# A change to a kernel

A Trainium2 kernel in Tile for eight cores. Each change is traced through the code before it is run; then its result is given, and at the end why.

## The inputs

From the reference program:

~~~python
kernel_name = 'mk_macaron_d1_jaxref_r8_440fea'
~~~

The reference program's inputs, by name, type and shape, before any split over the cores:

~~~text
L0_attn_x: bfloat16 [8, 256, 256]
L0_attn_Wq: bfloat16 [256, 256]
L0_attn_bq: bfloat16 [256]
L0_attn_Wk: bfloat16 [64, 256]
L0_attn_bk: bfloat16 [64]
L0_attn_Wv: bfloat16 [64, 256]
L0_attn_bv: bfloat16 [64]
L0_attn_Wo: bfloat16 [256, 256]
L0_attn_bo: bfloat16 [256]
L0_attn_q_gain: bfloat16 [16]
L0_ffn_router_w: bfloat16 [8, 256]
L0_ffn_gate_w: bfloat16 [8, 512, 256]
L0_ffn_up_w: bfloat16 [8, 512, 256]
L0_ffn_down_w: bfloat16 [8, 256, 512]
~~~

## The kernel

This version passes the check below. Parts that the changes do not touch are left out, as marked.

~~~python
import numpy as np
import concourse.bass as bass
import concourse.tile as tile
from concourse import mybir
from concourse.masks import make_identity
BF = mybir.dt.bfloat16
F32 = mybir.dt.float32
I32 = mybir.dt.int32
ALU = mybir.AluOpType
ACT = mybir.ActivationFunctionType
AX = mybir.AxisListType
NE, I, H, S = 8, 512, 256, 256
NH, NKV, HD = 16, 4, 16
NC = 4
LN_EPS = 1e-5
RMS_EPS = 1.1920929e-07
TOP_P = 0.9
GAIN_SAFE = 8.0
EXP_SET, SILU_SET = "natural_log_exp_and_others", "silu_and_others"
def input_shard_spec():
    all8 = ("core_a", "core_b", "hbm")
    return {
        "L0_attn_x": (all8, None, None),
        "L0_ffn_gate_w": (all8, None, None),
        "L0_ffn_up_w": (all8, None, None),
        "L0_ffn_down_w": (all8, None, None),
    }
def _rope_table():
    inv = 1.0 / 10000.0 ** (np.arange(0, HD, 2, dtype=np.float32) / HD)
    fr = np.outer(np.arange(S, dtype=np.float32), inv).astype(np.float32)
    c, s = np.cos(fr), np.sin(fr)
    return np.concatenate([c, c, s, -s], axis=1).astype(np.float32)
def _tie_table():
    t = np.zeros((128, NE, NE), np.float32)
    for e in range(NE):
        t[:, e, :e] = -1e-38
    return t.reshape(128, NE * NE)
class Buf:
    def __init__(self, plan, make, tag=None):
        self.plan, self.make, self.tag = plan, make, tag
        self._t = None
        self.writers, self.readers, self.users = [], [], 0
        self.held = False
        self.bank = None
    @property
    def t(self):
        if self._t is None:
            self._t = self.make()
        return self._t
    def __getitem__(self, k):
        return self.t[k]
class Op:
    __slots__ = ("eng", "dur", "fn", "alts", "deps", "bufs", "prio", "seq", "end", "start", "bl", "ndep", "kids", "ready", "name", "extra")
LAT = {"PE": 0.20, "ACT": 0.16, "DVE": 0.17, "POOL": 0.12, "DMA": 0.0, "SEND": 0.0, "REG": 0.0}
ORDER = ("DMA", "SEND", "REG", "PE", "DVE", "ACT", "POOL")
HOLD = 0.6
SLACK = 0.25
class Plan:
    def __init__(self, slots):
        self.ops, self.slots, self.prio, self.extra, self.slow = [], slots, 0, 0.0, 1.0
    def buf(self, make, tag=None, psum=False):
        b = Buf(self, make, tag)
        if psum:
            b.bank = ("", -1.0)
        return b
    def op(self, eng, dur, fn, r=(), w=(), after=(), hold=(), name="", extra=0.0):
        o = Op()
        o.alts = dict(zip(eng, dur)) if isinstance(eng, (list, tuple)) else None
        o.eng, o.dur = (eng[0], dur[0]) if o.alts else (eng, dur * self.slow if eng == "PE" else dur)
        o.fn, o.prio, o.seq, o.name, o.extra = fn, self.prio, len(self.ops), name, extra or self.extra
        deps = {id(a): a for a in after}
        for b in r:
            for p in b.writers:
                deps[id(p)] = p
        for b in w:
            for p in b.readers:
                deps[id(p)] = p
        o.deps = list(deps.values())
        o.bufs = list({id(b): b for b in (*r, *w, *hold)}.values())
        for b in o.bufs:
            b.users += 1
        for b in r:
            b.readers.append(o)
        for b in w:
            if b.readers:
                b.readers, b.writers = [], []
            b.writers.append(o)
        o.end = None
        self.ops.append(o)
        return o
    def run(self, warm=None, since=0.0, warm2=None, first=None, late={}, pace=0.11):
        for b in {id(b): b for o in self.ops for b in o.bufs if b.bank}.values():
            b.bank = ("", -1.0)
# ... lines 94 to 96 left out
        for o in self.ops:
            for d in o.deps:
                d.kids.append(o)
        for o in reversed(self.ops):
            o.bl = max(o.dur + max((LAT[o.eng] + k.bl for k in o.kids), default=0.0), o.extra)
        avail = {e: late.get(e, 0.0) for e in ORDER}
        pool = {e: [] for e in ORDER}
        slots = dict(self.slots)
        returns = []
        def enter(o):
            for e in o.alts or (o.eng,):
                pool[e].append(o)
        for o in self.ops:
            if o.ndep == 0:
                enter(o)
        t, done, order = 0.0, 0, []
        while done < len(self.ops):
# ... lines 114 to 117 left out
            for e in ORDER:
# ... lines 119 to 121 left out
                for o in pool[e]:
# ... lines 123 to 127 left out
                    for b in o.bufs:
                        if b.tag and not b.held:
                            need[b.tag] = need.get(b.tag, 0) + 1
                    if any(slots[k] < n for k, n in need.items()):
# ... lines 132 to 145 left out
                avail[e] = o.end
                order.append(o)
                done += 1
                progress = True
                for b in o.bufs:
                    if b.bank:
                        b.bank = (e, o.end + LAT[e])
                    if b.tag and not b.held:
                        b.held = True
                        slots[b.tag] -= 1
                    b.users -= 1
                    if b.tag and b.users == 0:
                        returns.append((o.end + LAT[e], b.tag))
                for k in o.kids:
                    lat = 0.0 if k.eng == e and e in ("PE", "DMA", "SEND") else 0.12 if k.eng == e else LAT[e] + 0.08 * (k.eng == "PE")
                    k.ready = max(k.ready, o.end + lat)
                    k.ndep -= 1
                    if k.ndep == 0:
                        enter(k)
            if not progress:
                nxt = [a for a in avail.values() if a > t + 1e-9]
                nxt += [o.ready for p in pool.values() for o in p if o.ready > t + 1e-9]
                nxt += [r[0] for r in returns if r[0] > t + 1e-9]
                nxt += [b.bank[1] for p in pool.values() for o in p for b in o.bufs if b.bank and b.bank[1] > t + 1e-9]
                assert nxt, ("plan: no op can run", slots, [(e, o.name, [b.tag for b in o.bufs if b.tag and not b.held]) for e in ORDER for o in pool[e]])
                t = min(nxt)
        if warm:
            fill, last = [], since
            if first:
                last = min(o.end for o in order if o.name == first)
                since = last
            for o in order:
# ... lines 178 to 184 left out
                for k in range(int((o.start - a - 0.1) / pace)):
                    w = Op()
                    w.eng, w.alts, w.fn, w.start, w.end, w.name, w.prio = "PE", None, warm, a + pace * k, a + pace * k + 0.066, "warm", 0
                    fill.append(w)
                last = o.end
            order = sorted(order + fill, key=lambda o: o.start)
        self.order, self.ops = order, []
        for o in order:
            o.fn(o.eng) if o.alts else o.fn()
def pe(*cols):
    return sum(max(c, 8) * 0.000513 + 0.0015 for c in cols)
def dve(n, rate=1.0):
    return 0.063 + n / 960.0 / rate
def act(n):
    return 0.055 + n / 1200.0
def pl(n):
    return 0.1 + n * 0.0022
def kernel(tc, ins, outs):
# ... lines 203 to 209 left out
    V, A, G, T = nc.vector, nc.scalar, nc.gpsimd, nc.tensor
    P = Plan({"gu": 3, "at": 4, "sg": 6, "a": 6})
# ... lines 212 to 217 left out
    ):
        cnt = [0]
        def sb(name, shape, dt=F32):
            cnt[0] += 1
            n = f"{name}_{cnt[0]}"
            return P.buf(lambda: cp.tile(shape, dt, name=n))
        def at(name, shape, dt=F32):
            return P.buf(lambda: pa.tile(shape, dt, name=name, tag="at"), "at", True)
        def gu(name, shape, dt=F32):
            return P.buf(lambda: pg.tile(shape, dt, name=name, tag="gu"), "gu", True)
        def ff(name):
            return P.buf(lambda: fp.tile([128, 4, 128], BF, name=name, tag=name), name)
        op = P.op
        def copy(n, dst, src, r, w, name="", first="DVE", rate=2):
            eng = ("DVE", "ACT") if first == "DVE" else ("ACT", "DVE")
            cost = {"DVE": dve(n, rate), "ACT": act(n)}
            op(eng, [cost[e] for e in eng],
               lambda e: V.tensor_copy(out=dst(), in_=src()) if e == "DVE" else A.copy(out=dst(), in_=src()), r=r, w=w, name=name)
# ... lines 236 to 249 left out
        def load(eng, buf, dst, src, at_us):
            eng.dma_start(out=dst, in_=src)
            arrive.append((at_us, buf))
        load(nc.sync, wg_n[0], wg_n[0][:], gv[:, 0:1], 2.2)
        load(nc.scalar, wu_n[0], wu_n[0][:], uv[:, 0:1], 2.72)
# ... lines 255 to 271 left out
        for us, buf in arrive:
            dma = op("DMA", us - last_at, lambda: None, w=[buf], after=[dma] if last_at else [])
            last_at = us
        tie = lambda: tab[:, 0:64].rearrange("p (a b) -> p a b", a=NE)
# ... lines 276 to 280 left out
        def f():
            G.memset(upper[:], 1.0)
            G.affine_select(out=upper[:], in_=upper[:], pattern=[[1, 128]], compare_op=ALU.is_gt, fill=0.0,
                            base=0, channel_multiplier=-1)
            G.iota(slot[:], pattern=[[1, 128], [0, NE]], base=1, channel_multiplier=0, allow_small_or_imprecise_dtypes=True)
        op("POOL", 2.2, f, w=[upper, slot], after=[])
        ones = sb("ones", [128, 128], BF)
        op("DVE", 0.15, lambda: V.memset(ones[:], 1.0), w=[ones])
        eps = sb("eps", [128, 1])
        op("DVE", 0.06, lambda: V.memset(eps[:], LN_EPS), w=[eps])
        act_set = [None]
        def use_set(name, after=()):
            act_set[0] = P.buf(None)
            return op("ACT", 1.3, lambda: A.preload_act_table_set(name), after=after, w=[act_set[0]], name="set")
        use_set(EXP_SET)
        mw = [sb(f"mw{c}", [128, 768], BF) for c in range(NC)]
        W = [cp.tile([128, NE, 768], BF, name=f"W{c}") for c in range(NC)]
        Wgu = [P.buf(None) for _ in range(NC)]
        Wd = [P.buf(None) for _ in range(NC)]
        every = [cp.tile([128, 8, H], BF, name=f"every{t}") for t in range(2)]
# ... lines 301 to 305 left out
        def send(dst, src, sem):
            inc = cc.remote_dma_broadcast_einops(dst, src, remote_sem=sem, repeat="R p f -> S p R f")
            waits.append((sem, inc, dst))
        def flush():
            for sem, inc, dst in waits:
                cc.wait_inc(sem, inc, acquire=[dst])
            waits.clear()
        sends = []
        def prep(c, lo, hi, sem, wbufs, us):
# ... lines 315 to 327 left out
            copy(n, lambda: mw[c][:, lo:hi], lambda: tp[:, lo // 128:hi // 128, :].rearrange("p a b -> p (a b)"), [tp], [mwb], f"mw{c}",
                 "DVE" if c == 0 else "ACT")
            sends.append(op("POOL", 0.05, lambda: send(W[c][:, :, lo:hi], mw[c][:, lo:hi], sem), r=[mwb], after=sends[-1:], name="send"))
            o = op("SEND", us, lambda: None, after=sends[-1:], w=wbufs, name="arrive")
            return o
        op("SEND", 5.1, lambda: None)
        prep(0, 0, 512, cc.sems[NC + 2], [Wgu[0]], 3.5)
        prep(0, 512, 768, cc.sems[0], [Wd[0]], 1.46)
        for c in range(1, NC):
            if c < NC - 1:
                prep(c, 0, 768, cc.sems[c], [Wgu[c], Wd[c]], 4.4)
            else:
                prep(c, 0, 512, cc.sems[c], [Wgu[c]], 2.95)
                prep(c, 512, 768, cc.sems[NC + 3], [Wd[c]], 1.46)
        arr = op("POOL", 0.0, flush, after=sends, name="flush")
        W_ready = arr
        cmask = sb("cmask", [128, 4, 128], BF)
# ... lines 345 to 349 left out
        def memsets():
# ... lines 351 to 356 left out
            for t in range(2):
# ... lines 358 to 361 left out
                G.memset(sqb[t][:], 16.0 * RMS_EPS)
        op("POOL", 5.0, memsets, w=[cmask, cmaskT, *qpad, *kpad, *vaug, *sqb], after=[arr], name="memsets")
        rwT = sb("rwT", [128, 2, 8])
        rwh, rwl = sb("rwh", [128, 2, 8], BF), sb("rwl", [128, 2, 8], BF)
        tpr = at("tpr", [128, 2, 8], BF)
        def f():
            for hc in range(2):
                T.transpose(tpr[:, hc, :], rwn[:, hc * 128:(hc + 1) * 128], ident[0:8, 0:8])
# ... lines 370 to 373 left out
        def f():
            for hc in range(2):
                T.matmul(srp[:], lhsT=ones[:], rhs=rwb[:, hc, :], start=(hc == 0), stop=(hc == 1))
        op("PE", 0.06, f, r=[ones, rwb], w=[srp], name="srp")
        op("DVE", dve(16), lambda: V.scalar_tensor_tensor(out=rwT[:], in0=srp[:].unsqueeze(1).to_broadcast([128, 2, 8]), scalar=-1.0 / H,
                                                         in1=rwb[:], op0=ALU.mult, op1=ALU.add), r=[srp, rwb], w=[rwT], name="rwT")
        def split(n, src, hi, lo, r, w):
            op("DVE", dve(n), lambda: V.tensor_copy(out=hi(), in_=src()), r=r, w=w, name="split")
            op("DVE", dve(n), lambda: V.tensor_tensor(out=lo(), in0=src(), in1=hi(), op=ALU.subtract), r=r + w, w=w, name="split")
        split(16, lambda: rwT[:], lambda: rwh[:], lambda: rwl[:], [rwT], [rwh, rwl])
        def rsqrt(n, out_, src, srcv, bias=None):
            op("ACT", 0.1 + n / 1200, lambda: A.activation(out=out_[:], in_=srcv(), func=ACT.Ln, bias=bias[:] if bias else 0.0, scale=1.0),
               r=[src, act_set[0]] + ([bias] if bias else []), w=[out_], name="ln")
            op("ACT", 0.1 + n / 1200, lambda: A.activation(out=out_[:], in_=out_[:], func=ACT.Exp, scale=-0.5), r=[out_, act_set[0]], w=[out_], name="rs")
        xns = []
        def normalise(src, srcv, mv, mvv, rs, rsv):
            xn = sb("xn", [128, H], BF)
            xns.append(op("DVE", dve(256), lambda: V.tensor_scalar(out=xn[:], in0=srcv(), scalar1=mvv(), scalar2=rsv(),
                                                                   op0=ALU.subtract, op1=ALU.mult), r=[src, mv, rs], w=[xn], name="xn"))
            return xn
        def ln_transposed(src, srcv, t):
            st, mv, rs = sb("lnst", [128, 6]), sb("lnmv", [128, 2]), sb("lnrs", [128, 1])
            op("DVE", dve(256), lambda: V.bn_stats(out=st[:], in_=srcv()), r=[src], w=[st], name="bn")
            op("DVE", 0.08, lambda: V.bn_aggr(out=mv[:], in_=st[:]), r=[st], w=[mv], name="aggr")
            rsqrt(1, rs, mv, lambda: mv[:, 1:2], eps)
            xn = normalise(src, srcv, mv, lambda: mv[:, 0:1], rs, lambda: rs[:, 0:1])
            tp = at("tpx", [128, 2, 128], BF)
            def f():
                for hc in range(2):
                    T.transpose(tp[:, hc, :], xn[:, hc * 128:(hc + 1) * 128], ident[:])
            op("PE", pe(128, 128), f, r=[xn, ident], w=[tp], name="tpx")
            xT = sb(f"xT{t}", [128, 2, 128], BF)
            copy(256, lambda: xT[:], lambda: tp[:], [tp], [xT], "xT", "ACT")
            return xT
        def router(lraw, lrawv, rs, n):
            lt, mx, pr, sm = sb("lt", [128, n, 8]), sb("rmx", [128, n]), sb("pe", [128, n, 8]), sb("sm", [128, n])
            op("DVE", dve(8 * n), lambda: V.tensor_copy(out=lt[:], in_=lrawv()), r=[lraw], w=[lt], name="lt")
            op("DVE", dve(8 * n), lambda: V.tensor_reduce(out=mx[:], in_=lt[:], axis=AX.X, op=ALU.max, negate=True), r=[lt], w=[mx], name="mx")
            lm = sb("lm", [128, n, 8])
            op("DVE", dve(8 * n), lambda: V.tensor_tensor(out=lm[:], in0=lt[:], in1=mx[:].unsqueeze(2).to_broadcast([128, n, 8]), op=ALU.add),
               r=[lt, mx], w=[lm], name="lm")
            prs = []
            for t in range(n):
                prs.append(op("ACT", 0.2, lambda t=t: A.activation(out=pr[:, t], in_=lm[:, t], func=ACT.Exp, scale=rs[:, t:t + 1]),
                              r=[lm, rs, act_set[0]], w=[pr], name="pr"))
            lgv = lambda: lt[:]
# ... lines 420 to 427 left out
            op("DVE", dve(64 * n), lambda: V.tensor_tensor(out=df[:], in0=df[:], in1=pj(), op=ALU.mult), r=[df, pr], w=[df])
            op("DVE", dve(64 * n), lambda: V.tensor_reduce(out=ex[:], in_=df[:], axis=AX.X, op=ALU.add), r=[df], w=[ex])
            op("DVE", dve(8 * n), lambda: V.tensor_reduce(out=sm[:], in_=pr[:], axis=AX.X, op=ALU.add), r=[pr], w=[sm])
            op("DVE", dve(n), lambda: V.tensor_scalar(out=thr[:], in0=sm[:], scalar1=TOP_P, scalar2=None, op0=ALU.mult), r=[sm], w=[thr])
            op("DVE", dve(n), lambda: V.reciprocal(out=rc[:], in_=sm[:]), r=[sm], w=[rc])
            keep, wq = [], []
            for t in range(n):
                k = sb("keep", [128, NE], BF)
                op("DVE", 0.08, lambda t=t, k=k: V.tensor_scalar(out=k[:], in0=ex[:, t], scalar1=thr[:, t:t + 1], scalar2=None,
                                                                op0=ALU.is_le), r=[ex, thr], w=[k])
                keep.append(k)
            late = []
            for t in range(n):
                w_ = sb("wq", [128, NE], BF)
                kp = sb("kp", [128, NE])
                def g(t=t, w_=w_, kp=kp):
                    op("DVE", 0.08, lambda: V.scalar_tensor_tensor(out=kp[:], in0=ex[:, t], scalar=thr[:, t:t + 1], in1=pr[:, t],
                                                                  op0=ALU.is_le, op1=ALU.mult), r=[ex, thr, pr], w=[kp])
                    op("DVE", 0.08, lambda: V.tensor_scalar(out=w_[:], in0=kp[:], scalar1=rc[:, t:t + 1], scalar2=0.5,
                                                           op0=ALU.mult, op1=ALU.mult), r=[kp, rc], w=[w_])
                late.append(g)
                wq.append(w_)
            return keep, wq, late, prs
        Pt = [sb(f"P{t}", [128, 128, NE], BF) for t in range(2)]
        PT = [sb(f"PT{t}", [128, NE, 128], BF) for t in range(2)]
        Pth = [[P.buf(None) for eh in range(2)] for t in range(2)]
        Pw = [sb(f"Pw{t}", [128, 128, NE], BF) for t in range(2)]
        xg = [[sb(f"xg{eh}{hc}", [128, 4, 128], BF) for hc in range(2)] for eh in range(2)]
        ysb = [sb(f"ysb{e}", [128, H], BF) for e in range(NE)]
        def positions(keep, t, prev):
            ps = at("pos", [128, NE])
            def f():
                T.matmul(ps[:], lhsT=upper[:], rhs=keep[:], start=True, stop=prev is None)
                if prev is not None:
                    T.matmul(ps[:], lhsT=ones[:], rhs=prev[:], start=False, stop=True)
            op("PE", 0.08, f, r=[upper, keep, ones] + ([prev] if prev is not None else []), w=[ps], name="pos")
            v = sb("v", [128, NE], BF)
            op("DVE", 0.08, lambda: V.scalar_tensor_tensor(out=v[:], in0=ps[:], scalar=1.0, in1=keep[:], op0=ALU.add, op1=ALU.mult),
               r=[ps, keep], w=[v], name="v")
            return v
        def overflow_flag(keep, unsafe=None):
            ps = at("cnt", [1, NE])
            def f():
                for t in range(2):
                    T.matmul(ps[:], lhsT=ones[:, 0:1], rhs=keep[t][:], start=(t == 0), stop=(t == 1))
            op("PE", 0.08, f, r=[ones, *keep], w=[ps], name="cnt")
            m, fl = sb("cmax", [1, 1]), sb("flag", [1, 1], I32)
            op("DVE", 0.08, lambda: V.tensor_reduce(out=m[:], in_=ps[:], axis=AX.X, op=ALU.max), r=[ps], w=[m])
            op("DVE", 0.08, lambda: V.tensor_scalar(out=fl[:], in0=m[:], scalar1=128.5, scalar2=unsafe[0:1, 0:1] if unsafe else None,
                                                           op0=ALU.is_gt, **({"op1": ALU.max} if unsafe else {})),
               r=[m] + ([unsafe] if unsafe else []), w=[fl])
            return fl
        def one_hot(v, t, behind=False):
            halves = [(0, 4), (4, 8)]
            for lo, hi in halves:
                P.prio = int(behind and lo > 0)
                op("DVE", dve(128 * (hi - lo), 2), lambda lo=lo, hi=hi: V.tensor_tensor(
                    out=Pt[t][:, :, lo:hi], in0=v[:, lo:hi].unsqueeze(1).to_broadcast([128, 128, hi - lo]), in1=slot[:, :, lo:hi], op=ALU.is_equal),
                    r=[v, slot], w=Pth[t][lo // 4:(hi + 3) // 4], name="P")
            P.prio = 0
        def gather_tokens(xn, first=()):
            gats, banks = [], [(at if k > (2 if first else 1) else gu)("xgp", [128, 128, 4]) for k in range(4)]
            for t in range(2):
                for k, ps in enumerate(banks):
                    eh, hc = k // 2, k % 2
                    gats.append(op("PE", pe(512), lambda t=t, eh=eh, hc=hc, ps=ps: T.matmul(
                        ps[:], lhsT=xn[t][:, hc * 128:(hc + 1) * 128], rhs=Pt[t][:, :, eh * 4:eh * 4 + 4], start=(t == 0), stop=(t == 1)),
                        r=[xn[t], Pth[t][eh]], w=[ps], after=first, name="gat", extra=32.0 - k))
                    if t:
                        copy(512, lambda eh=eh, hc=hc: xg[eh][hc][:].rearrange("p e s -> p s e"), lambda ps=ps: ps[:], [ps], [xg[eh][hc]], "xg",
                             "ACT" if hc == 0 else "DVE", 1)
            return gats
        def weighted(wq, t, bank, extra=0.0, after=(), eng="DVE"):
            op(eng, dve(1024, 2) if eng == "DVE" else 2.4, lambda: (V if eng == "DVE" else G).tensor_tensor(
                out=Pw[t][:], in0=Pt[t][:], in1=wq[:].unsqueeze(1).to_broadcast([128, 128, NE]), op=ALU.mult), r=[*Pth[t], wq] + ([b for x in xg for b in x] if after else []), w=[Pw[t]], name="Pw")
            tp, prio = bank("tpP", [128, NE, 128], BF), P.prio
            if t:
                P.prio = 0
            def f():
                for e in range(NE):
                    T.transpose(tp[:, e, :], Pw[t][:, :, e], ident[:])
            op("PE", pe(*[128] * 8), f, r=[Pw[t], ident], w=[tp], after=after, name="tpP", extra=extra)
            P.extra, most = 5.0, P.extra
            for k in range(2):
                q = slice(4 * k, 4 * k + 4)
                copy(512, lambda q=q: PT[t][:, q], lambda q=q: tp[:, q], [tp, *(b for x in xg for b in x)], [PT[t]], "PT", "ACT")
            P.prio, P.extra = prio, most
        class Experts:
            def __init__(self, tag, major, x=None):
                self.tag = tag
                self.accb = P.buf(lambda: pacc.tile([128, 2, 256], F32, name="acc" + tag, tag="acc"), psum=True)
                self.sgs = []
                self.y = {}
                self.count = [0] * NE
                self.first = True
                self.scattered = 0
                self.x, self.after = x, []
                for n, unit in enumerate(major):
                    self.unit(unit, n)
            def unit(self, unit, n):
                rest = 1.58 * (NE - n) + 2.0
                g, u = gu("g", [128, 4, 128]), gu("u", [128, 4, 128])
                sg, a = ff("sg"), ff("a")
                cs = sorted({c for e, c in unit})
                ehs = sorted({e // 4 for e, c in unit})
                src = [xg[eh][hc] for eh in ehs for hc in range(2)]
                def mm(dst, off):
                    for j, (e, c) in enumerate(unit):
                        for hc in range(2):
                            T.matmul(dst[:, j, :], lhsT=W[c][:, e, off + hc * 128:off + (hc + 1) * 128],
                                     rhs=xg[e // 4][hc][:, e % 4, :], start=(hc == 0), stop=(hc == 1))
                wr = [Wgu[c] for c in cs]
                go = op("PE", pe(*[128] * 8), lambda: mm(g, 0), r=wr + src, w=[g], after=[W_ready], name="g", extra=rest + 2.5)
                self.sgs += [op("ACT", act(512), lambda: A.activation(out=sg[:], in_=g[:], func=ACT.Silu), r=[g, act_set[0]], w=[sg], name="sg")]
                op("PE", pe(*[128] * 8), lambda: mm(u, 256), r=wr + src, w=[u], name="u", extra=rest + 2.0)
                op("DVE", dve(512), lambda: V.tensor_tensor(out=a[:], in0=sg[:], in1=u[:], op=ALU.mult), r=[sg, u], w=[a], name="a")
                if n == 5 and self.x is not None:
                    self.residual(self.x, go)
                pairs = sorted({e // 2 for e, c in unit})
                for p in pairs:
                    if p not in self.y:
                        self.y[p] = at("y", [128, 2, H])
                def down():
                    for j, (e, c) in enumerate(unit):
                        k = self.count[e]
                        self.count[e] += 1
                        T.matmul(self.y[e // 2][:, e % 2, :], lhsT=a[:, j, :], rhs=W[c][:, e, 512:768],
                                 start=(k == 0 and self.count[e ^ 1] == 0), stop=(k == NC - 1), skip_group_check=True)
                op("PE", pe(*[256] * 4), down, r=[a] + [Wd[c] for c in cs], w=[self.y[p] for p in pairs], name="down", extra=rest)
                for e, c in unit:
                    self.left = getattr(self, "left", [NC] * NE)
# ... lines 559 to 561 left out
            def finish(self, e):
# ... lines 563 to 568 left out
                def f():
                    for t in range(2):
                        T.matmul(self.accb[:, t, :], lhsT=PT[t][:, e, :], rhs=ysb[e][:],
                                 start=self.first, stop=last and t == 1, skip_group_check=True)
                        self.first = False
                op("PE", pe(256, 256), f, r=[*PT, ysb[e]], w=[self.accb], after=self.after, name="scat")
            def residual(self, x, go):
                def f():
                    T.matmul(self.accb[:].rearrange("p a b -> p (a b)"), lhsT=ident[:], rhs=x[:].rearrange("p a b -> p (a b)"),
                             start=True, stop=False, skip_group_check=True)
                self.first = False
                self.after = [op("PE", pe(512), f, r=[x, ident], w=[self.accb], after=[go], name="scat")]
        PARTS = [(0, 0, 128), (0, 128, 256), (1, 0, 256)]
        class ByTile(Experts):
            def finish(self, e):
                y = self.y[e // 2]
                rest = 1.58 * (NE - e) + 2.0
                op(("ACT", "DVE"), (act(256), dve(256)), lambda q: (V.tensor_copy if q == "DVE" else A.copy)(out=ysb[e][:], in_=y[:, e % 2, :]),
                   r=[y], w=[ysb[e]], name="ysb", extra=rest)
            def scatter(self, k):
                t, lo, hi = PARTS[k]
                acc = P.buf(lambda: pacc.tile([128, 128], F32, name="acco0", tag="acc"), psum=True) if k == 0 else at(f"acco{k}", [128, hi - lo])
                for e in range(NE):
                    op("PE", pe(hi - lo), lambda e=e: T.matmul(acc[:], lhsT=PT[t][:, e, :], rhs=ysb[e][:, lo:hi], start=(e == 0), stop=(e == NE - 1)),
                       r=[PT[t], ysb[e]], w=[acc], name="scat", extra=1.0 - 0.3 * k)
                return acc
            def add(self, k, acc):
                t, lo, hi = PARTS[k]
                op("DVE", dve(hi - lo), lambda: V.tensor_tensor(out=mine[t][:, lo:hi], in0=acc[:], in1=x2[t][:, lo:hi], op=ALU.add),
                   r=[acc, x2[t]], w=[mineh[k]], name=f"fin{k}", extra=2.0)
                op("POOL", 0.3, lambda: send(every[t][:, :, lo:hi], mine[t][:, lo:hi], outsem[k]), r=[mineh[k]], name="gather", extra=2.0)
        def warmer(name, pool=pacc, tag="acc"):
            b = P.buf(lambda: pool.tile([128, 512], F32, name=name, tag=tag))
            return lambda: T.matmul(b[:, 0:128], lhsT=ones[:], rhs=ones[:], start=True, stop=True)
        CHUNKED = [[(eh * 4 + j, c) for j in range(4)] for c in range(NC) for eh in range(2)]
        BY_EXPERT = [[(e, c) for c in range(NC)] for e in range(NE)]
        def load_flag(flag, after):
            got = []
            op("REG", 0.0, lambda: got.append(nc.values_load(flag[0:1, 0:1], min_val=0, max_val=1)), r=[flag], after=after, name="reg")
            return got
        def overflow(over, vs, wqs, xn, acc, more=lambda: None):
            with tc.If(over[0] > 0):
                use_set(SILU_SET)
                for t in range(2):
                    op("DVE", 0.08, lambda t=t: V.tensor_scalar(out=vs[t][:], in0=vs[t][:], scalar1=-128.0, scalar2=None, op0=ALU.add),
                       r=[vs[t]], w=[vs[t]])
                    one_hot(vs[t], t)
# ... lines 616 to 620 left out
                if late:
                    zero = sb("zero", [128, 1], BF)
                    V.memset(zero[:], 0.0)
                    acc = pa.tile([128, 2, 256], F32, name="acco", tag="at")
                    T.matmul(acc[:].rearrange("p a b -> p (a b)"), lhsT=ones[:], rhs=zero[:].to_broadcast([128, 512]), start=True, stop=False, skip_group_check=True)
                with tc.For_i(0, NE, 1) as e:
                    one = bass.ds(e, 1)
                    pick = lambda t: Pt[t][:, :, one].rearrange("p s o -> p (s o)")
                    ps = pg.tile([128, 2, 128], F32, name="xgp", tag="gu")
                    for hc in range(2):
                        for t in range(2):
                            T.matmul(ps[:, hc], lhsT=xn[t][:, hc * 128:(hc + 1) * 128], rhs=pick(t), start=(t == 0), stop=(t == 1))
                    V.tensor_copy(out=xge[:], in_=ps[:])
                    ps = pa.tile([128, 1], F32, name="wsp", tag="at")
                    tp = pa.tile([128, 2, 128], BF, name="tpP", tag="at")
                    for t in range(2):
                        T.matmul(ps[:], lhsT=pick(t), rhs=wqs[t][:, one], start=(t == 0), stop=(t == 1))
                        T.transpose(tp[:, t], pick(t), ident[:])
                    V.tensor_copy(out=wse[:], in_=ps[:])
                    V.tensor_copy(out=pte[:], in_=tp[:])
                    g = pg.tile([128, 4, 128], F32, name="g", tag="gu")
                    u = pg.tile([128, 4, 128], F32, name="u", tag="gu")
# ... lines 643 to 649 left out
                    y = pg.tile([128, H], F32, name="y", tag="gu")
# ... lines 651 to 655 left out
                if late:
                    for t in range(2):
                        V.tensor_tensor(out=x2[t][:], in0=acc[:, t, :], in1=x2[t][:], op=ALU.add)
                more()
                P.run()
        def ffn1_pre():
            tp = at("tpraw", [128, 2, 2, 128], BF)
            def f():
                for t in range(2):
                    for hc in range(2):
                        T.transpose(tp[:, t, hc, :], xin[:, t, hc * 128:(hc + 1) * 128], ident[:])
# ... lines 667 to 676 left out
            def f():
                for t in range(2):
                    for hc in range(2):
                        for k, w_ in enumerate((rwh, rwl)):
                            T.matmul(lg[:, t], lhsT=xr[:, t, hc, :], rhs=w_[:, hc, :], start=(hc == k == 0), stop=(hc == k == 1))
            op("PE", 0.25, f, r=[xr, rwh, rwl], w=[lg], name="lg")
            xn = [normalise(xin, lambda t=t: xin[:, t, :], mv, lambda t=t: mv[:, t, 0:1], rs, lambda t=t: rs[:, t:t + 1])
                  for t in range(2)]
            return xn, router(lg, lambda: lg[:], rs, 2)
        def ffn2_pre(yq, t):
            st, mv, rs = sb("lnst", [128, 6]), sb("lnmv", [128, 2]), sb("lnrs", [128, 1])
            op("DVE", dve(256), lambda: V.bn_stats(out=st[:], in_=yq[:, 0:256]), r=[yq], w=[st], name="bn")
            op("DVE", 0.08, lambda: V.bn_aggr(out=mv[:], in_=st[:]), r=[st], w=[mv], name="aggr")
            rsqrt(1, rs, mv, lambda: mv[:, 1:2], eps)
            keep, wq, late, prs = router(yq, lambda: yq[:, 256:264].unsqueeze(1), rs, 1)
            if t:
                nb, xn = sb("nb", [128, 1]), sb("xn", [128, H], BF)
                op("DVE", 0.07, lambda: V.scalar_tensor_tensor(out=nb[:], in0=mv[:, 0:1], scalar=-1.0, in1=rs[:], op0=ALU.mult, op1=ALU.mult),
                   r=[mv, rs], w=[nb], name="nb")
                xns.append(op("ACT", act(256), lambda: A.activation(out=xn[:], in_=yq[:, 0:256], func=ACT.Identity, scale=rs[:, 0:1], bias=nb[:]),
                              r=[yq, rs, nb], w=[xn], after=prs, name="xn"))
            else:
                xn = normalise(yq, lambda: yq[:, 0:256], mv, lambda: mv[:, 0:1], rs, lambda: rs[:, 0:1])
            op("ACT", act(256), lambda: A.copy(out=x2[t][:], in_=yq[:, 0:256]), r=[yq], w=[x2[t]], after=xns[-1:], name="x2")
            return xn, keep[0], wq[0], late[0], prs[0]
        kT = [sb("kT", [128, 256], BF)]
        kTh = [P.buf(None) for _ in range(2)]
# ... lines 704 to 709 left out
        def attn_weights():
            tp = gu("tpwa", [128, 2, 3, 128], BF)
            def f():
                for hc in range(2):
                    for r in range(2):
                        T.transpose(tp[:, hc, r, :], wq_n[:, r, hc * 128:(hc + 1) * 128], ident[:])
                    T.transpose(tp[:, hc, 2, :], wkv_n[:, hc * 128:(hc + 1) * 128], ident[:])
            op("PE", 0.4, f, r=[wq_n, wkv_n, ident], w=[tp])
            op("ACT", act(768), lambda: A.copy(out=wqkvT[:], in_=tp[:].rearrange("p a b c -> p a (b c)")), r=[tp], w=[wqkvT])
            op("DVE", 0.07, lambda: V.memset(gaink[:], 4.0), w=[gaink])
            op("DVE", 0.08, lambda: V.tensor_copy(out=gaink[:, 0:16], in_=gain_bf[:]), r=[gain_bf, gaink], w=[gaink])
        def out_weights():
            tp2 = gu("tpwo", [128, 2, 2, 128], BF)
            def f():
                for hc in range(2):
                    for r in range(2):
                        T.transpose(tp2[:, hc, r, :], wo_n[:, r, hc * 128:(hc + 1) * 128], ident[:])
# ... lines 727 to 729 left out
            def f():
                for eh in range(2):
                    for k in range(4):
                        T.matmul(w2[:, eh], lhsT=wo_n[:, k // 2, eh * 128:(eh + 1) * 128], rhs=(rwh, rwl)[k % 2][:, k // 2, :],
                                 start=(k == 0), stop=(k == 3))
                for hc in range(2):
                    T.matmul(bt[:, hc:hc + 1], lhsT=bo[:, hc * 128:(hc + 1) * 128], rhs=ones[0:1, 0:1], start=True, stop=True)
# ... lines 737 to 740 left out
            def f():
                for k in range(4):
                    T.matmul(c2[:], lhsT=bT[:, k // 2:k // 2 + 1], rhs=(rwh, rwl)[k % 2][:, k // 2, :], start=(k == 0), stop=(k == 3))
# ... lines 744 to 759 left out
        def qk(src, srcv, t, with_v=True):
# ... lines 761 to 763 left out
            for o_ in (qkv, qkva):
                op("PE", pe(384), lambda o_=o_: T.matmul(o_[:], lhsT=ones[0:1, :], rhs=bqkv[:], start=True, stop=False), r=[ones, bqkv], w=[o_], name="bias")
            for o_ in (qkv, qkva):
                def f(o_=o_):
                    for hc in range(2):
                        T.matmul(o_[:], lhsT=hT[:, hc, :], rhs=wqkvT[:, hc, :], start=False, stop=(hc == 1))
                op("PE", pe(384, 384), f, r=[hT, wqkvT], w=[o_], name="qkv")
            sq = sqb[t]
            op("ACT", act(320), lambda: A.activation(out=sq[:, :, 0:16], in_=qkva[:, 0:320].rearrange("p (a b) -> p a b", a=20), func=ACT.Square),
# ... lines 773 to 777 left out
            op("DVE", dve(320), lambda: V.tensor_tensor(out=ta[:], in0=qkz(), in1=rp(0, 16), op=ALU.mult), r=[qkv, tab], w=[ta], name="ta")
            op("DVE", dve(340), lambda: V.tensor_reduce(out=ss[:], in_=sq[:], axis=AX.X, op=ALU.add), r=[sq], w=[ss], name="ss")
            rsqrt(20, rr, ss, lambda: ss[:])
            op("DVE", dve(20), lambda: V.tensor_tensor(out=rr[:], in0=rr[:], in1=gaink[:], op=ALU.mult), r=[rr, gaink], w=[rr], name="gain")
            op("DVE", dve(160), lambda: V.tensor_tensor(out=tb[:, :, 0:8], in0=qkz()[:, :, 8:16], in1=rp(16, 24), op=ALU.mult),
               r=[qkv, tab], w=[tb], name="tb")
            op("DVE", dve(160), lambda: V.tensor_tensor(out=tb[:, :, 8:16], in0=qkz()[:, :, 0:8], in1=rp(24, 32), op=ALU.mult),
               r=[qkv, tab], w=[tb], name="tb")
            op("DVE", dve(320), lambda: V.tensor_tensor(out=ta[:], in0=ta[:], in1=tb[:], op=ALU.add), r=[ta, tb], w=[ta], name="rope")
            if with_v:
                op("ACT", act(64), lambda: A.copy(out=vaug[t][:, :, 0:16], in_=qkva[:, 320:384].rearrange("p (a b) -> p a b", a=4)),
# ... lines 789 to 797 left out
            def f():
                T.transpose(tp[:, 4, :], kpad[t][:].rearrange("p a b -> p (a b)"), ident[:])
                for r in range(4):
                    T.transpose(tp[:, r, :], qpad[t][:, r].rearrange("p a b -> p (a b)"), ident[:])
            op("PE", pe(*[128] * 5), f, r=[qpad[t], kpad[t], ident], w=[tp], name="tpq")
            copy(128, lambda: kT[0][:, t * 128:(t + 1) * 128], lambda: tp[:, 4, :], [tp], [kTh[t]], "kT")
            copy(512, lambda: qT[:], lambda: tp[:, 0:4, :], [tp], [qT], "qT", "ACT")
            return qT
        def true_max(src, srcv, t):
# ... lines 807 to 809 left out
            for g in range(4):
                for rp_ in range(0, 4, nr):
                    sps = gu("sps", [128, nr, nk * 128])
                    def f(g=g, rp_=rp_, sps=sps):
                        T.matmul(sps[:, :, t * 128:(t + 1) * 128], lhsT=ident[:], rhs=cmask[:, 0:nr, :],
                                 start=True, stop=False, skip_group_check=True)
                        for j in range(nr):
                            T.matmul(sps[:, j, :], lhsT=qT[32 * g:32 * g + 32, rp_ + j, :],
                                     rhs=kT[0][32 * g:32 * g + 32, 0:nk * 128],
                                     start=False, stop=(j == nr - 1), skip_group_check=True)
                    op("PE", pe(nr * 128, 512), f, r=[qT, *kTh[:nk], cmask, ident], w=[sps], name="sps")
                    op("DVE", dve(512), lambda g=g, rp_=rp_, sps=sps: V.tensor_reduce(
                        out=qpad[t][:, rp_:rp_ + nr, g, 16], in_=sps[:], axis=AX.X, op=ALU.max, negate=True),
                       r=[sps], w=[qpad[t]], name="max")
        exps = []
        def attention(src, srcv, t, qT2):
            nk = t + 1
            P.prio = 1
            xh, xl, xhT = sb("xh", [128, H], BF), sb("xl", [128, H], BF), sb("xhT", [128, 2, 128], BF)
            op(("ACT", "POOL"), (act(256), 0.6), lambda e: A.copy(out=xh[:], in_=srcv()) if e == "ACT" else G.tensor_copy(out=xh[:], in_=srcv()),
               r=[src], w=[xh], name="xh")
            op("POOL", 0.7, lambda: G.tensor_tensor(out=xl[:], in0=srcv(), in1=xh[:], op=ALU.subtract), r=[src, xh], w=[xl], name="xl")
            tpx = at("tpxh", [128, 2, 128], BF)
            def f():
                for hc in range(2):
                    T.transpose(tpx[:, hc, :], xh[:, hc * 128:(hc + 1) * 128], ident[:])
            op("PE", pe(128, 128), f, r=[xh, ident], w=[tpx], name="tpxh")
            copy(256, lambda: xhT[:], lambda: tpx[:], [tpx], [xhT], "xhT", "ACT")
            yq = at("yq", [128, 264])
            def f():
                T.matmul(yq[:], lhsT=ones[0:1, :], rhs=boc[:], start=True, stop=False, skip_group_check=True)
                T.matmul(yq[:, 256:264], lhsT=ones[0:1, :], rhs=bol[:], start=False, stop=False, skip_group_check=True)
                for x in (xh, xl):
                    T.matmul(yq[:, 0:256], lhsT=ident[:], rhs=x[:], start=False, stop=False, skip_group_check=True)
                for hc in range(2):
                    for w_ in (rwh, rwl):
                        T.matmul(yq[:, 256:264], lhsT=xhT[:, hc, :], rhs=w_[:, hc, :], start=False, stop=False, skip_group_check=True)
            op("PE", pe(264, 8, 256, 256, 8, 8, 8, 8) + 0.1, f, r=[ones, boc, bol, xh, xl, ident, xhT, rwh, rwl], w=[yq], name="yres")
            P.prio = 0
            pts = {}
            for g in range(4):
                for kt in reversed(range(nk)):
                    sps = gu("spt", [128, 4, 128])
                    op("PE", pe(512), lambda g=g, kt=kt, sps=sps: T.matmul(
                        sps[:], lhsT=kT[0][32 * g:32 * g + 32, kt * 128:(kt + 1) * 128], rhs=qT2[32 * g:32 * g + 32], start=True, stop=True),
                        r=[kTh[kt], qT2], w=[sps], name="spt", extra=90.0 - 10 * t - g)
                    pt = sb("pt", [128, 4, 128], BF)
                    exps.append(op("ACT", act(512), lambda pt=pt, sps=sps: A.activation(out=pt[:], in_=sps[:], func=ACT.Exp),
                                   r=[sps, act_set[0]], w=[pt], name="exp", extra=90.0 - 10 * t - g))
                    if kt == t and g % 2 == 0:
                        op("POOL", 0.58, lambda pt=pt: G.affine_select(out=pt[:], in_=pt[:], pattern=[[0, 4], [1, 128]],
                                                                      compare_op=ALU.is_ge, fill=0.0, base=0, channel_multiplier=-1),
                           r=[pt], w=[pt], name="aff")
                    elif kt == t:
                        op("DVE", dve(512, 2), lambda pt=pt: V.tensor_tensor(out=pt[:], in0=pt[:], in1=cmaskT[:], op=ALU.min),
                           r=[pt, cmaskT], w=[pt], name="mask")
                    pts[g, kt] = pt
            P.extra = 70.0 * t
            for h in range(2):
                ops = at("ops", [128, 8, 17])
                for g in range(2 * h, 2 * h + 2):
                    def f(g=g, ops=ops):
                        for r in range(4):
                            for kt in range(nk):
                                T.matmul(ops[:, 4 * (g % 2) + r, :], lhsT=pts[g, kt][:, r, :], rhs=vaug[kt][:, g, :],
                                         start=(kt == 0), stop=(kt == nk - 1))
                    op("PE", 0.12 * nk, f, r=[*[pts[g, kt] for kt in range(nk)], *vaug[:nk]], w=[ops], name="pv")
                rec, on = sb("rec", [128, 8]), sb("on", [128, 8, 16], BF)
                op("DVE", 0.11, lambda ops=ops, rec=rec: V.reciprocal(out=rec[:], in_=ops[:, :, 16]), r=[ops], w=[rec], name="rec")
                op("DVE", dve(128), lambda ops=ops, rec=rec, on=on: V.tensor_tensor(
                    out=on[:], in0=ops[:, :, 0:16], in1=rec[:].unsqueeze(2).to_broadcast([128, 8, 16]), op=ALU.mult), r=[ops, rec], w=[on], name="on")
                tp3 = at("tpo", [128, 128], BF)
                op("PE", pe(128), lambda on=on, tp3=tp3: T.transpose(tp3[:], on[:].rearrange("p a b -> p (a b)"), ident[:]), r=[on, ident], w=[tp3], name="tpo")
                oT = sb("oT", [128, 128], BF)
                copy(128, lambda oT=oT: oT[:], lambda tp3=tp3: tp3[:], [tp3], [oT], "oT")
                def f(h=h, oT=oT):
                    T.matmul(yq[:], lhsT=oT[:], rhs=woT[:, h, :], start=False, stop=False, skip_group_check=True)
                    T.matmul(yq[:, 256:264], lhsT=oT[:], rhs=wol[:, h, :], start=False, stop=(h == 1), skip_group_check=True)
                op("PE", pe(264, 8), f, r=[oT, woT, wol], w=[yq], name="yps")
            return yq
        x1 = sb("x1", [128, 2, H])
        x2 = [sb(f"x2_{t}", [128, H]) for t in range(2)]
        mine = [sb(f"mine{t}", [128, H], BF) for t in range(2)]
        mineh = [P.buf(None) for k in range(3)]
        outsem = [cc.sems[k] for k in (NC, NC + 1, NC + 4)]
        with tc.manual_schedule(engines={mybir.EngineType.PE, mybir.EngineType.Activation, mybir.EngineType.DVE, mybir.EngineType.Pool}):
            P.prio = 0
            xn, (keep, wq, late, pr) = ffn1_pre()
            use_set(SILU_SET, pr)
            v = [positions(keep[t], t, keep[0] if t else None) for t in range(2)]
            for t in range(2):
                one_hot(v[t], t)
            gats = gather_tokens(xn)
            P.prio = 1
            for g in late:
                g()
            P.prio = 0
            for t in range(2):
                weighted(wq[t], t, gu, 3.0, gats)
            P.prio = 1
            flag = overflow_flag(keep, bounds())
            P.prio = 0
            f1 = Experts("f1", CHUNKED, x=xin)
            flag = load_flag(flag, f1.sgs[-1:])
            attn_weights()
            P.extra = 30.0
            out_weights()
            P.extra = 0.0
            use_set(EXP_SET, f1.sgs)
            P.run(warmer("warm1"), 5.0)
            def args1(t):
                return f1.accb, lambda: f1.accb[:, t, :], t
            def copy1():
                op("ACT", act(512), lambda: A.copy(out=x1[:], in_=f1.accb[:]), r=[f1.accb], w=[x1], after=xns[-2:], name="x1")
            def more1():
                use_set(EXP_SET)
                for t in range(2):
                    true_max(*args1(t))
            overflow(flag, v, wq, xn, f1.accb, more1)
            pre = []
            qTs = {}
            for t in range(2):
                P.extra, P.prio = (0.0 if t else 60.0), t
                qTs[t] = qk(*args1(t))
            P.prio = 1
            P.extra = 0.0
            copy1()
            P.prio = 0
            exps.clear()
            P.slow = 1.5
            for t in range(2):
                yq = attention(x1, lambda t=t: x1[:, t, :], t, qTs[t])
                P.extra = 0.0 if t else 60.0
                pre.append(ffn2_pre(yq, t))
            P.extra = 0.0
            xn, keep, wq, late, pr = zip(*pre)
            use_set(SILU_SET, [*pr, xns[-1]])
            v = []
            for t in range(2):
                P.extra = 0.0 if t else 40.0
                v.append(positions(keep[t], t, keep[0] if t else None))
                one_hot(v[t], t, t == 0)
            P.extra = 0.0
            gats = gather_tokens(xn, exps)
            for t in range(2):
                P.prio, P.extra = 1, (0.0 if t else 30.0)
                late[t]()
                weighted(wq[t], t, at, 9.0 if t else 0.0, gats if t else (), "DVE" if t else "POOL")
                P.extra, P.slow = 0.0, 1.0
            P.prio = 1
            flag = overflow_flag(keep)
            P.prio = 0
            f2 = ByTile("f2", BY_EXPERT)
            accs = [f2.scatter(k) for k in range(2)]
            flag = load_flag(flag, f2.sgs[-1:])
            P.run(warmer("warm2", pg, "gu"), 0.0, warmer("warm3"), None, {"PE": 1.0})
            overflow(flag, v, wq, xn, None)
            for k in range(2):
                f2.add(k, accs[k])
            f2.add(2, f2.scatter(2))
            op("POOL", 0.0, flush, after=P.ops[-1:], name="flush")
            P.run()
        for t in range(2):
            (nc.sync, nc.scalar)[t].dma_start(out=out[:, t * 128:(t + 1) * 128, :].rearrange("r p h -> p r h"), in_=every[t][:])
        col.__exit__(None, None, None)
~~~

## The check

Each version is built for the chip and then run in the instruction-level simulator with its race detector on. The run must end, and the outputs must be finite and agree with the reference within bounds. A version can fail by a data race, a semaphore race, a deadlock, NaN or inf, wrong values, a read of memory that it has not written, or a refusal by the build. The simulator fills memory that was never written with NaN and refuses most reads of bytes that still belong to an earlier tile. Tile gives a tile its slot at its first write; tiles of one tag take their slots in the order in which the code first writes them, while other ready work may be reordered; a deadlock over slots is found when the kernel is built.

## Change 1, to the kernel above

~~~diff
--- before.py
+++ after.py
@@ -864,7 +864,7 @@
                         op("DVE", dve(512, 2), lambda pt=pt: V.tensor_tensor(out=pt[:], in0=pt[:], in1=cmaskT[:], op=ALU.min),
                            r=[pt, cmaskT], w=[pt], name="mask")
                     pts[g, kt] = pt
-            P.extra = 70.0 * t
+            P.extra = 66.0 + 4 * t
             for h in range(2):
                 ops = at("ops", [128, 8, 17])
                 for g in range(2 * h, 2 * h + 2):
@@ -939,14 +939,14 @@
             P.slow = 1.5
             for t in range(2):
                 yq = attention(x1, lambda t=t: x1[:, t, :], t, qTs[t])
-                P.extra = 0.0 if t else 60.0
+                P.extra = 64.0 if t else 60.0
                 pre.append(ffn2_pre(yq, t))
             P.extra = 0.0
             xn, keep, wq, late, pr = zip(*pre)
             use_set(SILU_SET, [*pr, xns[-1]])
             v = []
             for t in range(2):
-                P.extra = 0.0 if t else 40.0
+                P.extra = 62.0 if t else 40.0
                 v.append(positions(keep[t], t, keep[0] if t else None))
                 one_hot(v[t], t, t == 0)
             P.extra = 0.0
~~~

### Trace

1. Hunk by hunk.
 - `P.extra = 66.0 + 4 * t`: the floor under `pv`, `rec`, `on`, `tpo`, `oT`, `yps` goes from 0 to 66 for t=0; for t=1 it is 70, as before. It touches "at" tiles `ops`, `tpo` and the accumulator `yq`.
 - `P.extra = 64.0 if t else 60.0`: the floor under `ffn2_pre` for t=1 goes from 0 to 64. Buffers `st`, `mv`, `rs`, router tiles, `xn`, `x2`.
 - `P.extra = 62.0 if t else 40.0`: the floor under `positions` and `one_hot` for t=1 goes from 0 to 62. "at" tile `pos`, buffers `v`, `Pt[1]`.
 No shape, index, semaphore, tag or operand changes.

2. What the number does. `o.bl = max(o.dur + max(...), o.extra)` is the only printed use; the selection key in `run` is left out. Engines then issue in the order that `order` gives. Can a new order break a data edge of `o.deps`? No: `k.ndep == 0` must hold before `enter(k)`, so every reader follows its recorded writers. Tile adds the semaphores from the traced accesses.

3. Recorded edges are not all edges. `for b in w: for p in b.readers` adds no edge between two writers with no reader between them. Two of the accumulators open to reordering are `yq` (`yres` with `start=True`, then `yps`) and `xgp` (`gat` t=0 with `start=True`, then t=1).

4. Can `yps` come before `yres`? For t=1 the chain floor stays 70, and `yres` now inherits at least 64 from the readers of `yq` in `ffn2_pre`, so it gains. For t=0 the `pv` chain formerly inherited 60 or more through `yq`; it now has 66 or more. `yps` still waits for `exp`, `pv`, `rec`, `on`, `tpo`, `oT`; `yres` waits for `x1`, `xh`, `xl`, `xhT`. The `spt` and `exp` floors of 87 to 90 and 77 to 80 stay above both, so their contest with the `yres` inputs is not altered. The order rests on timing, and the small rise does not visibly turn it.

5. Can `gat` t=1 come before t=0 in a bank? Each t=0 `gat` needs `Pth[0][eh]`, each t=1 `gat` needs `Pth[1][eh]`, and both have floor 32-k. If `Pth[1][1]` were made first, t=1 would accumulate onto old contents and t=0 would overwrite it. The `one_hot` floor is now 62 for t=1 against 40 for t=0, and the t=0 upper half already has `P.prio = int(behind and lo > 0)` = 1.

6. Timing of step 5. t=0 has 4 exps (about 0.48 µs each), t=1 has 8. `pv` t=0 can start after the first four while the other eight keep ScalarE busy near 3.9 µs. The t=1 chain then still needs `pv`, `on`, `tpo`, `yps`, `bn`, two ScalarE hops in `rsqrt`, the router and `positions`. `positions(keep[1], 1, keep[0])` also needs `keep[0]`, so the first router's `keep` must be done before `v[1]`. A t=0 half of `one_hot` takes 0.063 + 512/960/2 = 0.33 µs, and VectorE has gaps in that t=1 chain. Likely t=0 first, but no line forces it; HOLD's use in `run` is left out.

7. Slots of "at" (4). Worst mix: `yq`1, `tpP`0 (held until its `PT` copies, which read all `xg`), `xgp` k=3 (held until t=1 gathers), and one more. The remaining slot must serve `ops`, `tpo`, `pos` of t=1. `ops` is freed by `on`, `tpo` by `oT`, `pos` by `v`; none holds its slot while asking for another. If `yq`0 has the fourth, its last readers are `bn`, `lt`, `xn` and `x2`, which need no slot. So one slot always comes free and the plan's assert is not reached by this route.

8. Slots of "gu" (3). `gather_tokens(xn, exps)` orders all `gat` after every exp, so no `spt` is outstanding when three `xgp` take the slots. `warmer("warm2", pg, "gu")` has no tag in the plan; where it stops lies in left-out lines of `run`, so that stays undecided.

9. Other places. `positions` t=1 reads `keep[0]` through a recorded edge. `rsqrt` and `pr` read `act_set[0]`, and `use_set(SILU_SET, [*pr, xns[-1]])` stays after both routers, so no table set is lost. The router tiles are separate `sb` tiles per t, so a swap of t=0 and t=1 work shares no bytes.

10. Weighing. No certain fault follows. The riskiest access is the t=1 `gat` into an `xgp` bank before its `start=True` partner; what favours it is the `keep[0]` edge in `positions` together with the long t=1 attention, not a plan edge. Should it turn, values would be wrong. The forecast is that the version passes, with moderate doubt.

Verdict before the run: it passes the check (chance of passing: 66 in 100).

### Result

The version read memory that it had not written, or went out of bounds.

~~~text
concourse.bass_interp.WorkerFailure: Worker process crashed during simulation: 1 (exit code 1), 2 (exit code 1), 3 (exit code 1), 4 (exit code 1), 5 (exit code 1), 6 (exit code 1), 7 (exit code 1), 8 (exit code 1)
Worker 1 raised RuntimeError: Attempt to read data for psum tensor xgp_1379 (id: 110) accessed memory that's potentially conflicting with
- spt_1163 (line 227, id: 98)
~~~

## Trying a fix

Step 5 found it: xgp_1379 is a "gu" bank still owned by spt_1163 because a t=1 `gat` (`start=False`, so it reads) ran before its t=0 partner. The repair can supply the missing writer edge, also for `yps`, `qkv` and `ByTile.scatter`; the floors can stay.

~~~diff
--- before.py
+++ after.py
@@ -493,5 +493,5 @@
                     gats.append(op("PE", pe(512), lambda t=t, eh=eh, hc=hc, ps=ps: T.matmul(
                         ps[:], lhsT=xn[t][:, hc * 128:(hc + 1) * 128], rhs=Pt[t][:, :, eh * 4:eh * 4 + 4], start=(t == 0), stop=(t == 1)),
-                        r=[xn[t], Pth[t][eh]], w=[ps], after=first, name="gat", extra=32.0 - k))
+                        r=[xn[t], Pth[t][eh]], w=[ps], after=[*first, *ps.writers[:1]], name="gat", extra=32.0 - k))
                     if t:
                         copy(512, lambda eh=eh, hc=hc: xg[eh][hc][:].rearrange("p e s -> p s e"), lambda ps=ps: ps[:], [ps], [xg[eh][hc]], "xg",
@@ -591,5 +591,5 @@
                 for e in range(NE):
                     op("PE", pe(hi - lo), lambda e=e: T.matmul(acc[:], lhsT=PT[t][:, e, :], rhs=ysb[e][:, lo:hi], start=(e == 0), stop=(e == NE - 1)),
-                       r=[PT[t], ysb[e]], w=[acc], name="scat", extra=1.0 - 0.3 * k)
+                       r=[PT[t], ysb[e]], w=[acc], after=acc.writers[:1], name="scat", extra=1.0 - 0.3 * k)
                 return acc
             def add(self, k, acc):
@@ -768,5 +768,5 @@
                     for hc in range(2):
                         T.matmul(o_[:], lhsT=hT[:, hc, :], rhs=wqkvT[:, hc, :], start=False, stop=(hc == 1))
-                op("PE", pe(384, 384), f, r=[hT, wqkvT], w=[o_], name="qkv")
+                op("PE", pe(384, 384), f, r=[hT, wqkvT], w=[o_], after=o_.writers[:1], name="qkv")
             sq = sqb[t]
             op("ACT", act(320), lambda: A.activation(out=sq[:, :, 0:16], in_=qkva[:, 0:320].rearrange("p (a b) -> p a b", a=20), func=ACT.Square),
@@ -886,5 +886,5 @@
                     T.matmul(yq[:], lhsT=oT[:], rhs=woT[:, h, :], start=False, stop=False, skip_group_check=True)
                     T.matmul(yq[:, 256:264], lhsT=oT[:], rhs=wol[:, h, :], start=False, stop=(h == 1), skip_group_check=True)
-                op("PE", pe(264, 8), f, r=[oT, woT, wol], w=[yq], name="yps")
+                op("PE", pe(264, 8), f, r=[oT, woT, wol], w=[yq], after=yq.writers[:1], name="yps")
             return yq
         x1 = sb("x1", [128, 2, H])
~~~

Each accumulating matmul now depends on the first writer of its own bank, the one with `start=True`, so no order can put it first. No edge makes a cycle, and no slot is added. The edges raise `bl` of the first writers and so can shift the order in `run`, whose key is left out. A slot wait or another fault hidden behind the crash is the remaining risk, and it looks small. Chance of passing: 77 in 100.

The patched version passed the check.

The run bears out the `gat` edge: the refused read of `xgp` is gone, though the four hunks were run together and the patched version was not run on a chip. It cures the fault with one edge per bank and keeps every floor, but gives up emitting a t=1 `gat` before its partner. The `yps`, `qkv` and `scat` hunks are not proven separately. The forecast's "Each accumulating matmul" is too wide: `down` gets no such edge and takes its `start` from `self.count` at emission.

## Why change 1 failed

`op` records no edge between two writers of a buffer that have no reader between them, while `gather_tokens` ties `start=(t == 0)` to the tile. Before the change only the planned order, in which t=1 had the lower `one_hot` floor (0 against 40), protected these lines. A chip would be harmed (not run): the Trainium skill's PSUM page says the later `first_mm` matmul clears the bits and overwrites, so the t=1 contribution is lost without an error.

The trace in hindsight. Step 3 found the missing edge, and step 5 the floors 62 against 40. Step 6 then closed it with "Likely t=0 first, but no line forces it". The assumption was that t=0's head start in attention lasts through `one_hot`. Durations were estimated for exps and one half of `one_hot`, but the new priorities were not carried through. Once both `v` are ready, the printed floor favours t=1 over the upper half of t=0, and so does the prio (0 against 1, as before the change) if a lower prio goes first; the selection key is not printed.

Step 10 also expected wrong values if the order turned. That holds for a chip, but the stated check stops earlier: it refuses a read of bytes of an earlier tile, and here a `start=False` first write into the "gu" slot that `spt` had written is such a read. Step 4 left `yq` on timing in the same way; the patched version orders it with `after=yq.writers[:1]`.

To carry over. When a change alters scheduling priorities, look for accumulation groups whose `start` flag is tied to a loop index or to one particular op while the plan records no edge between their matmuls. Treat an order that only timing holds as open, and expect a `start=False` first matmul into a reused slot to be refused as a read of the slot's earlier tile where that tile's matmuls left the `has_written` bits set.
